# A change to a kernel

A Trainium2 kernel in raw Bass. Each change is traced through the code before it is run; then its result is given, and at the end why.

## The inputs

From the reference program:

~~~python
kernel_name = 'mk_decoder_postln_d2_seqx_r8_8e0897'
~~~

The reference program's inputs, by name, type and shape:

~~~text
x: float32 [4, 256, 256]
ctx_512: float32 [4, 512, 64]
L0_attn_Wq: float32 [256, 256]
L0_attn_Wk: float32 [256, 256]
L0_attn_Wv: float32 [256, 256]
L0_attn_Wo: float32 [256, 256]
L0_xattn_Wq: float32 [2048, 256]
L0_xattn_w_kc_q: float32 [16, 128, 192]
L0_xattn_w_kc_kv: float32 [16, 128, 64]
L0_xattn_W_qr: float32 [16, 192, 64]
L0_xattn_W_kr: float32 [16, 64, 64]
L0_xattn_Wo: float32 [256, 2048]
L0_ffn_gate_w: float32 [8, 256]
L0_ffn_w13: float32 [8, 512, 256]
L0_ffn_w2: float32 [8, 256, 256]
L0_ffn_sw1: float32 [256, 256]
L0_ffn_sw2: float32 [256, 256]
L0_ffn_sw3: float32 [256, 256]
L0_ffn_expert_bias: float32 [8]
L1_attn_w_qkv: float32 [768, 256]
L1_attn_q_norm_w: float32 [256]
L1_attn_k_norm_w: float32 [256]
L1_attn_w_o: float32 [256, 256]
L1_xattn_Wq: float32 [2048, 256]
L1_xattn_w_kc_q: float32 [16, 128, 192]
L1_xattn_w_kc_kv: float32 [16, 128, 64]
L1_xattn_W_qr: float32 [16, 192, 64]
L1_xattn_W_kr: float32 [16, 64, 64]
L1_xattn_Wo: float32 [256, 2048]
L1_ffn_gate_w: float32 [32, 256]
L1_ffn_Wg: float32 [32, 256, 96]
L1_ffn_Wu: float32 [32, 256, 96]
L1_ffn_Wd: float32 [32, 96, 256]
L1_ffn_cWg: float32 [16, 256, 128]
L1_ffn_cWu: float32 [16, 256, 128]
L1_ffn_cWd: float32 [16, 128, 256]
~~~

## The kernel

This version passes the check below. Parts that the changes do not touch are left out, as marked.

~~~python
from contextlib import ExitStack
import numpy as np
# ... lines 3 to 8 stand in the diff
ALU = mybir.AluOpType
ACT = mybir.ActivationFunctionType
AX = mybir.AxisListType
P = 128
B, S, D = 4, 256, 256
NT = B * S // P
DC = D // P
L, DK = 512, 64
KC = L // P
H, K, DQ = 16, 128, 192
NPAIR = H // 2
UNITS = B * NPAIR * 2 * 2
E0, HID = 8, 256
BLK, QB = 32, 8
NH1, HD1, WIN = 16, 16, 128
# ... lines 24 to 42 stand in the diff
        ident = at(16, P)
        identb = at(16.5, P, BF16)
        small = at(17, 7 * 256)
        KV = at(24, B * KC * 2 * DK, pattern="p (n c d) -> p n c d", c=2, d=DK)
        KVT = at(32, B * L, pattern="p (b l) -> p b l", b=B)
        QT = at(40, NPAIR * B * S, pattern="p (g s) -> p g s", g=NPAIR)
        PW = at(72, NPAIR * D, pattern="p (g n) -> p g n", g=NPAIR)
        PR = [at(80 + 2 * i, L) for i in range(4)]
        PT = [at(88 + 8 * i, 4 * 2 * S, pattern="p (k h s) -> p k h s", k=KC, h=2) for i in range(2)]
        AR = 104
        cols = [0]
        def col(n):
            cols[0] += n
            return small[:, cols[0] - n:cols[0]]
        stats, aggr = col(6), col(2 * NT).rearrange("p (t c) -> p t c", c=2)
        vareps, rstd, mhalf = col(NT), col(NT), col(1)
        nmax, esum, rinv = col(8), col(8), col(8)
        ld = {}
        def load(eng, name, dst, src):
            ld[name] = sem("ld_" + name) if name not in ld else ld[name]
            eng.dma_start(dst, src).then_inc(ld[name], 16)
        def declare(*names):
            for n in names:
                ld[n] = sem("ld_" + n)
        declare("x", "xT", "a0qk", "a0v", "a0o", "kv", "kvtab", "ident", "x0fold", "x0proj")
        s_identb = sem("identb_ready")
        s_const = sem("const_ready")
        o_ready, y_added, var_ready, rstd_ready = sem("out_ready"), sem("y_added"), sem("var_ready"), sem("rstd_ready")
        xn_ready, xTp_ready, xT_ready = sem("xn_ready"), sem("xTp_ready"), sem("xT_ready")
        dve_step, act_step, pool_step = sem("dve_step"), sem("act_step"), sem("pool_step")
# ... lines 73 to 77 left out
        a0_qk, a0_qk_ev, a0_v, a0_v_ev = sem("a0_qk"), sem("a0_qk_ev"), sem("a0_v"), sem("a0_v_ev")
        a0_s, a0_max, a0_exp, a0_nrm = sem("a0_scores"), sem("a0_max"), sem("a0_exp"), sem("a0_normed")
        a0_t, a0_t_ev, a0_av, a0_o_ev = sem("a0_probsT"), sem("a0_probsT_ev"), sem("a0_av"), sem("a0_out_ev")
        kv_rot, kvt_mm, kvt_ev = sem("kv_rotated"), sem("kvT_psum"), sem("kvT_ready")
        fold_mm, fold_ev = sem("fold_psum"), sem("fold_ready")
        x_q, x_qev, x_rope = sem("q_psum"), sem("q_ready"), sem("q_rotated")
        x_s, x_max, x_exp, x_nrm = sem("scores"), sem("neg_max"), sem("probs"), sem("probs_normed")
        x_rec, x_t, x_tev_a, x_tev_d = sem("sum_recip"), sem("probsT_psum"), sem("probsT_even"), sem("probsT_odd")
        x_pv, x_ctx = sem("context_psum"), sem("context_ready")
        s_out = sem("out_stored")
        raw_ld = [sem(f"raw_loaded{i}") for i in range(3)]
        q_a, q_c, q_d = sem("q_exponents"), sem("q_rounded"), sem("q_clipped")
        declare("sw", "sw2", "gate", "route", "a1w", "a1tab", "a1n", "x1proj", "x1fold", "x1q", "x1tab")
        f_log, f_sig, f_hot = sem("f_logits"), sem("f_scores"), sem("f_onehots")
        f_wt, f_wt_ev = sem("f_wT_psum"), sem("f_wT_ready")
        f_up, f_silu, f_sh = sem("f_shared_psum"), sem("f_shared_silu"), sem("f_shared_ready")
        f_mr, f_mr_ev, f_qt, f_qt_ev = sem("f_mask_psum"), sem("f_mask_ready"), sem("f_tokT_psum"), sem("f_tokT_ready")
        f_qm, f_h, f_hs, f_hh = sem("f_masked_ready"), sem("f_hidden_psum"), sem("f_hidden_silu"), sem("f_hidden_ready")
        f_ht, f_ht_ev, f_hm = sem("f_hidT_psum"), sem("f_hidT_ready"), sem("f_hid_masked")
        a1_qkv, a1_sq, a1_v, a1_rs = sem("a1_qkv"), sem("a1_squares"), sem("a1_values"), sem("a1_rms")
        a1_qh, a1_ra, a1_qp, a1_tp, a1_tev = sem("a1_scaled"), sem("a1_cos"), sem("a1_rotated"), sem("a1_qkT"), sem("a1_qkT_ready")
        a1_pad, a1_s, a1_mx, a1_ex = sem("a1_padding"), sem("a1_scores"), sem("a1_neg_max"), sem("a1_probs")
        a1_sm, a1_rc, a1_nm, a1_t = sem("a1_masked"), sem("a1_recip"), sem("a1_normed"), sem("a1_probsT")
        a1_te_d, a1_te_a, a1_pv = sem("a1_probsT_first"), sem("a1_probsT_second"), sem("a1_pv")
# ... lines 102 to 107 stand in the diff
        wv0 = at(AR + 4, DC * D, pattern="p (c n) -> p c n", c=DC)
        wo0 = at(AR + 6, DC * D, pattern="p (c n) -> p c n", c=DC)
        qk = at(40, NT * 512, pattern="p (t n) -> p t n", t=NT)
        vT = at(56, DC * B * S, pattern="p (c s) -> p c s", c=DC)
        oT0 = at(64, DC * B * S, pattern="p (c s) -> p c s", c=DC)
        A0 = [at(80 + 2 * i, DC * D, pattern="p (m f) -> p m f", m=DC) for i in range(2)]
        AT0 = [at(84 + 2 * i, DC * D, pattern="p (c e) -> p c e", c=DC) for i in range(2)]
        a0nm, a0sum, a0rec = (col(2 * B).rearrange("p (b m) -> p b m", m=2) for _ in range(3))
# ... lines 116 to 131 left out
        FOLDS0, FOLDS1 = 14, 28
# ... lines 133 to 144 left out
        QM = [at(160 + 16 * i, E0 * DC * 512, BF16, "p (e c s) -> p e c s", e=E0, c=DC) for i in range(2)]
        HM = [at(kb, E0 * DC * 512, BF16, "p (e c s) -> p e c s", e=E0, c=DC) for kb in (112, 160, 176, 136)]
# ... lines 147 to 185 left out
        U1 = 12 * B
# ... lines 187 to 192 left out
        W2 = at(104, 2 * NPAIR * 3 * DK, pattern="p (v g c d) -> p v g c d", v=2, g=NPAIR, c=3)
        AQ = at(164, DC * H * DQ, pattern="p (c n) -> p c n", c=DC)
        qtab = at(128, 2 * 3 * S, pattern="p (v c s) -> p v c s", v=2, c=3)
        QR = [at(80 + 12 * i, 3 * 2 * 512, pattern="p (c v s) -> p c v s", c=3, v=2) for i in range(2)]
        BLOCKS = [(4 * I1, 4 * k) for k in range(E1 // 4)] + [(4 * IC1, 4 * k) for k in range(C1 // 4)]
        NB = len(BLOCKS)
# ... lines 199 to 211 stand in the diff
            load(sp, "xT", XT, a["xT"])
            load(sp, "a0qk", wqk, a["a0_wqk"])
            load(sp, "a0v", wv0, a["a0_wv"])
            load(sp, "x", X, a["x"])
            load(sp, "ident", ident, a["ident"])
            load(sp, "kv", kvraw, a["kv"])
            load(sp, "kvtab", kvtab, a["kvtab"])
            load(sp, "a0o", wo0, a["a0_wo"])
            for dst, name in ((wqr_0[0:64], "x0_wqr"), (wkr_0[0:64], "x0_wkr"), (kcqa_0, "x0_kcqa"),
                              (kcqb_0[0:64], "x0_kcqb"), (wq_0, "x0_wq")):
                load(sp, "x0fold", dst, a[name])
            for dst, name in ((kckv_0, "x0_kckv"), (wo_0, "x0_wo")):
                load(sp, "x0proj", dst, a[name])
# ... lines 225 to 230 left out
            sp.wait_ge(o_ready, NT)
            sp.wait_ge(kv_rot, 2)
            load(sp, "sw2", sw2T, a["f0_sw2"])
            for k in range(NW8):
                if k == 0:
                    sp.wait_ge(fold_ev, FOLDS0)
# ... lines 237 to 239 left out
            sp.wait_ge(o_ready, 2 * NT)
            load(sp, "a1n", nw1, a["a1_norm"])
            load(sp, "a1tab", rope1, a["a1_rope"])
# ... lines 243 to 245 left out
            load(sp, "a1tab", mask1, a["a1_mask"])
            load(sp, "a1w", wqkv, a["a1_wqkv"])
            load(sp, "a1w", wo1, a["a1_wo"])
            sp.wait_ge(o_ready, 3 * NT)
            for dst, name in ((kckv_1, "x1_kckv"), (wo_1, "x1_wo")):
                load(sp, "x1proj", dst, a[name])
            for dst, name in ((wqr_1, "x1_wqr"), (wkr_1, "x1_wkr")):
# ... lines 253 to 285 stand in the diff
                    if g >= 2:
                        pe.wait_ge(xT_ready, g - 1)
                    for c in range(DC):
                        mm = pe.transpose(ps[4 + t % 2][:, c * P:(c + 1) * P], X[:, t, c * P:(c + 1) * P], ident)
                    mm.then_inc(xTp_ready, 1)
                for t in range(NT):
                    g = NT * n + t
                    if g >= 2:
                        pe.wait_ge(y_added, g - 1)
                    product(t, ps[2 + t % 2][:, 0:D]).then_inc(o_ready, 1)
                    if t >= 2 and not last:
                        transposes(t - 2)
                if not last:
                    transposes(NT - 2)
                    transposes(NT - 1)
# ... lines 301 to 372 left out
            def fold_layer0():
# ... lines 374 to 380 left out
                pe.wait_ge(kvt_ev, B)
                for q0, n in ((0, P), (P, DQ - P)):
                    for g in range(2):
# ... lines 384 to 387 left out
                        mm.then_inc(fold_mm, 1)
                for g in range(2):
# ... lines 390 to 395 left out
                    mm.then_inc(fold_mm, 1)
                for c in range(DC):
                    for g in range(2):
# ... lines 399 to 403 left out
                        mm.then_inc(fold_mm, 1)
                pe.wait_ge(ld["x0proj"], 32)
                fold_outputs(bank, kckv_0, wo_0)
            def fold_outputs(bank, kckv, wo):
                for g in range(NPAIR // 2):
# ... lines 409 to 414 left out
                    mm.then_inc(fold_mm, 1)
            def queries_layer0():
                for half in range(2):
                    pe.wait_ge(xT_ready, NT * 0 + 4 * half + 4)
                    for p in range(NPAIR):
# ... lines 420 to 422 left out
                        if k == 0:
                            pe.wait_ge(fold_ev, FOLDS0)
# ... lines 425 to 428 left out
            def cross_attention(lay):
                u0, g0 = UNITS * lay, UNITS // 4 * lay
                for i in range(UNITS + 6):
                    if i < UNITS:
                        g, qt, hh = i // 4, i // 2 % 2, i % 2
                        b, p = g // NPAIR, g % NPAIR
                        if i == 0:
                            pe.wait_ge(x_qev, 16 * lay + 16)
                            pe.wait_ge(kvt_ev, B)
# ... lines 438 to 462 left out
            def cross_attention_out(lay):
                def product(t, bank):
                    pe.wait_ge(x_ctx, UNITS // 4 * lay + NPAIR * (t // 2 + 1))
# ... lines 466 to 469 left out
            def experts_layer0():
                pe.wait_ge(xT_ready, 2 * NT)
# ... lines 472 to 562 left out
            def window_attention():
# ... lines 564 to 573 left out
                for t in range(NT):
                    pe.wait_ge(xT_ready, 2 * NT + t + 1)
# ... lines 576 to 584 left out
                    mm.then_inc(a1_qkv, 1)
# ... lines 586 to 660 left out
            def fold_layer1():
# ... lines 662 to 667 left out
                pe.wait_ge(a1_at_ev, B)
                pe.wait_ge(a1_ao, B)
                fold_outputs(bank, kckv_1, wo_1)
                pe.wait_ge(ld["x1fold"], 32)
                for g in range(NPAIR // 2):
                    for v in range(2):
# ... lines 674 to 680 left out
                        mm.then_inc(fold_mm, 1)
                pe.wait_ge(ld["x1q"], 32)
                for h in range(H):
# ... lines 684 to 687 left out
                    mm.then_inc(fold_mm, 1)
            def queries_layer1():
                def narrow(k):
                    p = k % NPAIR
                    pe.wait_ge(x_rope, 3 * k + 3)
                    if k == 0:
                        pe.wait_ge(xT_ready, 4 * NT)
                    if k >= 2:
                        pe.wait_ge(x_qev, 16 + k - 1)
                    dst, src = ps[4 + k % 2], QR[k % 2]
# ... lines 698 to 705 left out
                for k in range(16):
                    half, p = k // NPAIR, k % NPAIR
                    if p == 0:
                        pe.wait_ge(xT_ready, 3 * NT + 4 * half + 4)
                    if k == 0:
                        pe.wait_ge(fold_ev, FOLDS0 + FOLDS1)
                    for ch in range(3):
# ... lines 713 to 715 left out
                        for c in range(DC):
                            mm = pe.matmul(ps[q % 4][:, :], AQ[:, c, (3 * p + ch) * P:(3 * p + ch + 1) * P],
                                           XT[:, c, half * 512:(half + 1) * 512], start=c == 0, stop=c == DC - 1)
                        mm.then_inc(x_q1, 1)
# ... lines 720 to 722 left out
            def experts_layer1():
                pe.wait_ge(xT_ready, 5 * NT)
                for t in range(NT):
                    for c in range(DC):
                        mm = pe.matmul(ps[6][:, t * E1:(t + 1) * E1], XT[:, c, t * P:(t + 1) * P], gate1[:, c, :],
                                       start=c == 0, stop=c == DC - 1)
                mm.then_inc(e_log, 1)
                for w in range(UF + 2):
# ... lines 731 to 745 stand in the diff
                        wd = BLOCKS[j // 4 % NB][0]
                        pe.wait_ge(e_a, j + 1)
                        if j >= 2:
                            pe.wait_ge(e_t_ev, j - 1)
                        for c in range(wd // P):
                            mm = pe.transpose(ps[4 + j % 2][:, c * P:(c + 1) * P], ab1[j % 2][:, c * P:(c + 1) * P], ident)
                        mm.then_inc(e_t, 1)
                    j = w - 2
# ... lines 754 to 760 stand in the diff
                            pe.wait_ge(e_sig, 1)
                        if j == 4 * NB:
# ... lines 763 to 797 stand in the diff
            def step(ins):
                link(dve, dve_step, "dve", ins)
            def output_and_layernorm(n):
                def normalise(t):
                    g = NT * n + t
                    dve.wait_ge(rstd_ready, g + 1)
                    dve.tensor_scalar(X[:, t, :], X[:, t, :], aggr[:, t, 0:1], rstd[:, t:t + 1],
                                      ALU.subtract, ALU.mult).then_inc(xn_ready, 1)
                for t in range(NT):
                    g = NT * n + t
                    if g == 0:
                        dve.wait_ge(ld["x"], 16)
                    dve.wait_ge(o_ready, g + 1)
                    dve.tensor_tensor(X[:, t, :], ps[2 + t % 2][:, 0:D], X[:, t, :], ALU.add).then_inc(y_added, 1)
                    dve.wait_ge(y_added, g + 1)
                    step(dve.bn_stats(stats, X[:, t, :]))
                    dve.bn_aggr(aggr[:, t, :], stats).then_inc(var_ready, 1)
                    dve.wait_ge(var_ready, g + 1)
                    if t >= 1:
                        normalise(t - 1)
                normalise(NT - 1)
            def channel_attention():
# ... lines 820 to 822 left out
                def neg_max(b):
# ... lines 824 to 826 left out
                    dve.tensor_scalar(a0nm[:, b, :], a0nm[:, b, :], SC0, None, ALU.mult).then_inc(a0_max, 1)
                neg_max(0)
                neg_max(1)
                for b in range(B):
                    dve.wait_ge(a0_exp, b + 1)
                    step(dve.reciprocal(a0rec[:, b, :], a0sum[:, b, :]))
                    for m in range(DC):
                        last = dve.tensor_scalar(A0[b % 2][:, m, :], A0[b % 2][:, m, :], a0rec[:, b, m:m + 1], None, ALU.mult)
                    last.then_inc(a0_nrm, 1)
# ... lines 836 to 843 left out
            def fold_layer0():
                f = [0]
                def copy(dst, parts=P):
                    dve.wait_ge(fold_mm, f[0] + 1)
# ... lines 848 to 907 left out
            def experts_layer0():
# ... lines 909 to 912 left out
                for t in range(NT):
                    last = dve.max(max0[:, t, :], choice0[:, t, :])
                step(last)
                for t in range(NT):
                    last = dve.max_index(idx0[:, t, :], max0[:, t, :], choice0[:, t, :])
                step(last)
                step(dve.tensor_copy(pick0[:, :, 0:2], idx0[:, :, 0:2]))
                for j in range(2):
                    last = dve.tensor_tensor(hot0[:, j, :, :], iota[:, 0:E0].unsqueeze(1).to_broadcast([P, NT, E0]),
# ... lines 922 to 924 left out
                for j in range(2):
                    last = dve.tensor_tensor(prod0[:, j, :, :], hot0[:, j, :, :], score0, ALU.mult)
# ... lines 927 to 937 left out
                def piece(n):
                    return q8[:, n // 2, 2 * (n % 2):2 * (n % 2) + 2, :].rearrange("p t d -> p (t d)")
                for n in range(9):
                    k = NW8 + n
                    if n < 8:
# ... lines 943 to 946 left out
                        for t in range(2):
                            last = dve.tensor_scalar(rawq[k % 2][:, t * D:(t + 1) * D], X[:, t0 + t, :],
# ... lines 949 to 955 left out
                def masked(s):
# ... lines 957 to 962 left out
                    for e in range(E0):
                        last = dve.tensor_tensor(QM[s % 2][:, e, :, :], qT8[:, s, :, :],
                                                 mrow[:, j * E0 + e:j * E0 + e + 1, h * 512:(h + 1) * 512].to_broadcast([P, DC, 512]),
                                                 ALU.mult)
                    last.then_inc(f_qm, 1)
                def hidden_masked(s):
# ... lines 969 to 971 left out
                    for e in range(E0):
                        last = dve.tensor_tensor(HM[s][:, e, :, :], qT8[:, s, :, :],
                                                 mrow[:, j * E0 + e:j * E0 + e + 1, h * 512:(h + 1) * 512].to_broadcast([P, DC, 512]),
                                                 ALU.mult)
                    last.then_inc(f_hm, 1)
# ... lines 977 to 979 left out
                for w in range(16):
# ... lines 981 to 984 left out
                    dve.tensor_tensor(rawq[k % 2][:, (w % 2) * D:(w % 2 + 1) * D], ps[w % 2][:, D:2 * D], sg0[w % 2][:, 0:D],
                                      ALU.mult).then_inc(f_hh, 1)
# ... lines 987 to 999 left out
            def window_attention():
# ... lines 1001 to 1004 left out
                for t in range(NT):
# ... lines 1006 to 1008 left out
                    for a2 in range(2):
                        last = dve.scalar_tensor_tensor(qh[t % 2][:, a2 * D:(a2 + 1) * D], ps[2 * (t % 2)][:, a2 * D:(a2 + 1) * D],
                                                        rs1[:, t, a2:a2 + 1], nw1[:, a2, :], ALU.mult, ALU.mult)
                    last.then_inc(a1_qh, 1)
                    dve.wait_ge(a1_qh, t + 1)
                    src = qh[t % 2].rearrange("p (h d) -> p h d", d=HD1)
                    rot = rb.rearrange("p (h d) -> p h d", d=HD1)
                    for lo, hi in ((0, hf), (hf, 0)):
                        last = dve.tensor_tensor(rot[:, :, lo:lo + hf], src[:, :, hi:hi + hf],
# ... lines 1018 to 1025 left out
                for n in range(U1 + 4):
                    if n < U1:
# ... lines 1028 to 1036 left out
                        dve.tensor_tensor(sm, ps[n % 3][:, :].rearrange("p (g w) -> p g w", g=g),
                                          m.unsqueeze(1).to_broadcast([P, g, w]), ALU.add).then_inc(a1_sm, 1)
                        dve.wait_ge(a1_sm, n + 1)
                        step(dve.tensor_reduce(mx1[n % 3][:, 0:g], sm, AX.X, ALU.max, negate=True))
                        dve.tensor_scalar(mx1[n % 3][:, 0:g], mx1[n % 3][:, 0:g], SC1, None, ALU.mult).then_inc(a1_mx, 1)
# ... lines 1042 to 1054 left out
            def fold_layer1():
                f = FOLDS0
                def copy(f, dst, src):
                    dve.wait_ge(fold_mm, f + 1)
                    dve.tensor_copy(dst, src).then_inc(fold_ev, 1)
# ... lines 1060 to 1069 left out
            def rotated_queries():
                dve.wait_ge(ld["x1tab"], 16)
                for k in range(16):
                    if k >= 2:
                        dve.wait_ge(x_q2, k - 1)
                    for ch in range(3):
                        q = 3 * k + ch
                        dve.wait_ge(x_q1, q + 1)
                        for v in range(2):
                            last = dve.tensor_tensor(QR[k % 2][:, ch, v, :].rearrange("p (b s) -> p b s", b=2),
                                                     ps[q % 4][:, :].rearrange("p (b s) -> p b s", b=2),
                                                     qtab[:, v, ch, :].unsqueeze(1).to_broadcast([P, 2, S]), ALU.mult)
                        last.then_inc(x_rope, 1)
            def experts_layer1():
# ... lines 1084 to 1086 left out
                dve.tensor_tensor(lg1, lg, red1.unsqueeze(2).to_broadcast([P, NT, E1]), ALU.subtract).then_inc(e_cent, 1)
                dve.wait_ge(e_sig, 1)
                for t in range(NT):
                    last = dve.max(max1[:, t, :], score1[:, t, :])
                step(last)
                for t in range(NT):
                    last = dve.max_index(idx1[:, t, :], max1[:, t, :], score1[:, t, :])
# ... lines 1094 to 1109 left out
                pairs = cw1.rearrange("p t (c g) -> p t c g", g=2)
                step(dve.tensor_tensor(cws1, pairs[:, :, :, 0], pairs[:, :, :, 1], ALU.add))
                step(dve.tensor_scalar(cws1, cws1, 0.05, None, ALU.mult))
                for w in range(UF):
                    n, t = w // 4, 4 * (w // (4 * NB)) + w % 4
                    wd, e0 = BLOCKS[n % NB]
                    cw = cw1 if n % NB < E1 // 4 else cws1
                    dve.wait_ge(e_silu, w + 1)
                    if w >= 2:
                        dve.wait_ge(e_t, w - 1)
                    for e in range(4):
                        o = slice(e * wd // 4, (e + 1) * wd // 4)
# ... lines 1122 to 1179 stand in the diff
            def channel_attention():
                for t in range(NT):
                    act.wait_ge(a0_qk, t + 1)
                    act.activation(qk[:, t, :], ps[t % 2][:, :], ACT.Copy).then_inc(a0_qk_ev, 1)
                def exps(b):
                    act.wait_ge(a0_max, b + 1)
                    if b >= 2:
                        act.wait_ge(a0_t, b - 1)
                    for m in range(DC):
                        last = act.activation(A0[b % 2][:, m, :], ps[4 + b % 2][:, m * D:(m + 1) * D], ACT.Exp,
                                              bias=a0nm[:, b, m:m + 1], scale=SC0, accum_out=a0sum[:, b, m:m + 1])
                    last.then_inc(a0_exp, 1)
                exps(0)
                exps(1)
                for b in range(B):
# ... lines 1195 to 1197 left out
                    act.activation(oT0[:, :, b * S:(b + 1) * S],
                                   ps[b % 2][:, :].rearrange("p (m s) -> p m s", m=DC), ACT.Copy).then_inc(a0_o_ev, 1)
            def queries():
                for k in range(16):
                    act.wait_ge(x_q, k + 1)
                    act.activation(QT[:, k % NPAIR, (k // NPAIR) * 512:(k // NPAIR + 1) * 512], ps[k % 4][:, :],
                                   ACT.Copy).then_inc(x_qev, 1)
            def cross_attention(lay):
                u0, g0 = UNITS * lay, UNITS // 4 * lay
                for i in range(UNITS + 6):
# ... lines 1208 to 1223 left out
                    if v >= 0 and v % 4 == 3 and v < UNITS:
# ... lines 1225 to 1227 left out
                        act.activation(QT[:, p, b * S:(b + 1) * S], ps[5 + g % 2][:, 0:S], ACT.Copy).then_inc(x_ctx, 1)
            def experts_layer0():
# ... lines 1230 to 1245 left out
                def turned(s, done, bank, ev):
                    act.wait_ge(done, s + 1)
                    act.activation(qT8[:, s, :, :], ps[bank + s % 2][:, :].bitcast(BF16).rearrange("p (c t) -> p c t", c=DC),
                                   ACT.Copy).then_inc(ev, 1)
# ... lines 1250 to 1264 left out
            def window_attention():
                for t in range(NT):
                    act.wait_ge(a1_qkv, t + 1)
                    for a2 in range(2):
                        last = act.activation(junk[:, a2 * D:(a2 + 1) * D], ps[2 * (t % 2)][:, a2 * D:(a2 + 1) * D], ACT.Square,
                                              accum_out=ss1[:, t, a2:a2 + 1])
                    last.then_inc(a1_sq, 1)
                    act.activation(V1[:, t, :], ps[2 * (t % 2) + 1][:, 0:D], ACT.Copy).then_inc(a1_v, 1)
                    act.wait_ge(a1_sq, t + 1)
                    for j in ([t - 2] if t < NT - 1 else [t - 2, t - 1, t]):
                        if j >= 0:
                            act.wait_ge(a1_tp, j + 1)
                            for a2, dst in enumerate((qT1, kT1)):
                                last = act.activation(dst[:, :, j * P:(j + 1) * P],
                                                      ps[4 + 2 * (j % 2) + a2][:, :].rearrange("p (c s) -> p c s", c=4), ACT.Copy)
                            last.then_inc(a1_tev, 1)
# ... lines 1281 to 1284 left out
                for n in range(U1 + 6):
                    if n < U1:
# ... lines 1287 to 1292 left out
                        for c in range(g):
                            last = act.activation(pr1[n % 3][:, c * w:(c + 1) * w], sm1[n % 3][:, c * w:(c + 1) * w], ACT.Exp,
                                                  bias=mx1[n % 3][:, c:c + 1], scale=SC1, accum_out=es1[n % 3][:, c:c + 1])
                        last.then_inc(a1_ex, 1)
                    j = n - 3
                    if 0 <= j < U1 and j // 4 % 3 != 0:
# ... lines 1299 to 1301 left out
                        act.activation(pt1[j % 3].rearrange("p c s -> p (c s)"), ps[3 + j % 2][:, :], ACT.Copy).then_inc(a1_te_a, 1)
                    if n >= 17 and (n - 17) % 12 == 0:
# ... lines 1304 to 1307 left out
                        act.activation(ao1[b % 2], ps[5 + b % 2][:, :], ACT.Copy).then_inc(a1_ao, 1)
                    if n >= 19 and (n - 19) % 12 == 0:
                        batch_outT((n - 19) // 12)
                batch_outT(B - 1)
            def narrow_queries():
                for k in range(16):
# ... lines 1314 to 1319 stand in the diff
                act.activation(score1.rearrange("p t e -> p (t e)"), ps[6][:, 0:NT * E1], ACT.Sigmoid).then_inc(e_sig, 1)
                act.activation(rw1.rearrange("p t e -> p (t e)"), lg1.rearrange("p t e -> p (t e)"), ACT.Exp).then_inc(e_exp, 1)
                for w in range(UF + 1):
                    if w < UF:
                        wd = BLOCKS[w // 4 % NB][0]
                        act.wait_ge(e_gu, w + 1)
                        if w >= 2:
                            act.wait_ge(e_a, w - 1)
                        act.activation(sg1[w % 2][:, 0:wd], ps[w % 2][:, 0:wd], ACT.Silu).then_inc(e_silu, 1)
                    j = w - 1
                    if j >= 0:
                        wd = BLOCKS[j // 4 % NB][0]
# ... lines 1332 to 1360 stand in the diff
            def step(ins):
# ... lines 1362 to 1371 stand in the diff
                def by_batch(v, d0, d1):
                    return v.rearrange("p (b k) d -> p b k d", b=B)[:, :, :, d0:d1]
                def table(i, d0, d1):
                    return kvtab[:, i:i + 1, :, d0:d1].to_broadcast([P, B, KC, d1 - d0])
                hf = DK // 2
                pool.tensor_tensor(by_batch(KV[:, :, 0, :], 0, DK), by_batch(kvraw, 0, DK), table(0, 0, DK), ALU.mult)
                pool.tensor_tensor(by_batch(kvtmp, 0, hf), by_batch(kvraw, hf, DK), table(1, 0, hf), ALU.mult)
                step(pool.tensor_tensor(by_batch(kvtmp, hf, DK), by_batch(kvraw, 0, hf), table(1, hf, DK), ALU.mult))
                pool.tensor_tensor(KV[:, :, 1, :], KV[:, :, 0, :], kvtmp, ALU.add).then_inc(kv_rot, 1)
                pool.wait_ge(kv_rot, 1)
                pool.tensor_copy(KV[:, :, 0, :], KV[:, :, 1, :]).then_inc(kv_rot, 1)
            def cross_attention(lay):
                u0 = UNITS * lay
                for i in range(UNITS):
# ... lines 1386 to 1391 stand in the diff
                ex = expo[k % 2]
                if part in (None, 0):
                    pool.wait_ge(q_a, k + 1)
                    step(pool.tensor_scalar(ex, ex, 1.5 * 2.0 ** 20, 1.0, ALU.mult, ALU.mult))
                if part in (None, 1):
                    step(pool.tensor_tensor(rnd[0], ex, src, ALU.add))
                if part in (None, 2):
                    if k >= 2:
                        pool.wait_ge(q_d, k - 1)
                    pool.tensor_tensor(rnd[1][k % 2], rnd[0], ex, ALU.subtract).then_inc(q_c, 1)
# ... lines 1402 to 1406 left out
            def window_attention():
                pool.wait_ge(o_ready, 3 * NT)
# ... lines 1409 to 1411 left out
                for t in range(NT):
                    pool.wait_ge(a1_sq, t + 1)
                    step(pool.tensor_scalar(sse1[:, t, :], ss1[:, t, :], 1.0 / D, RMS_EPS, ALU.mult, ALU.add))
                    pool.tensor_tensor(rs1[:, t, :], sse1[:, t, :], mhalf2, ALU.pow).then_inc(a1_rs, 1)
# ... lines 1416 to 1418 left out
                    pool.tensor_tensor(ra[t % 2].rearrange("p (h d) -> p h d", d=HD1),
                                       qh[t % 2].rearrange("p (h d) -> p h d", d=HD1),
                                       rope1[:, 0, t % 2:t % 2 + 1, :].to_broadcast([P, 32, HD1]), ALU.mult).then_inc(a1_ra, 1)
                for n in range(U1):
                    g = 4 if n // 4 % 3 == 0 else 2
                    pool.wait_ge(a1_rc, n + 1)
                    v = pr1[n % 3].rearrange("p (g w) -> p g w", g=g)
                    pool.tensor_tensor(v, v, rc1[n % 3][:, 0:g].unsqueeze(2).to_broadcast([P, g, 512 // g]), ALU.mult)\
                        .then_inc(a1_nm, 1)
            pool.memset(mhalf2, -0.5)
            step(pool.memset(mhalf, -0.5))
            pool.wait_ge(ld["ident"], 16)
# ... lines 1431 to 1455 stand in the diff
        w = np.asarray(w)
        return np.ascontiguousarray(w.reshape(w.shape[0] // n, n, w.shape[1]).transpose(1, 0, 2))
    def T(w):
        return np.asarray(w).T
    def rope(length, dim, pairs):
        inv = (f(1.0) / f(10000.0) ** (np.arange(0, dim, 2, dtype=f) / f(dim))).astype(f)
# ... lines 1462 to 1514 left out
    o["x1_tab"] = np.ascontiguousarray(np.stack([np.tile(c.T, (2, 1)), np.tile(turned, (2, 1))])
                                       .reshape(2, 3, P, S).transpose(2, 0, 1, 3))
    def blocks(g, u, d):
        e, _, n = np.asarray(g).shape
# ... lines 1519 to 1537 left out
~~~

## The check

Each version is built for the chip and then run in the instruction-level simulator with its race detector on. The run must end, and the outputs must be finite and agree with the reference within bounds. A version can fail by a data race, a semaphore race, a deadlock, NaN or inf, wrong values, a read of memory that it has not written, or a refusal by the build. The simulator fills memory that was never written with NaN and refuses most reads of bytes that still belong to an earlier tile. The race detector takes semaphore waits and drains, with what follows from them, as order. Queue order serves between TensorE's matmuls and transposes, except in the row-tile case below; on another engine it does not order a compute instruction's write after an earlier compute instruction's read, whatever the distance. It also counts as data races, when nothing orders them, two engines on one PSUM bank and 32-partition quadrant, reads included; two matmuls from different row tiles of one tiling mode into one bank and quadrant; and two Pool instructions in which different Q7 cores both read or both write the same 16 partitions, the cores being counted from each operand's start partition. A wait on an engine's compute instruction covers its earlier compute instructions. Most reads of SBUF or PSUM bytes last written under another tensor's name are refused, padding included.

## Change 1, to the kernel above

~~~diff
--- before.py
+++ after.py
@@ -3,6 +3,7 @@
 import concourse.bass as bass
 from concourse import mybir
 F32 = mybir.dt.float32
+F32R = mybir.dt.float32r
 BF16 = mybir.dt.bfloat16
 I32 = mybir.dt.int32
 U32 = mybir.dt.uint32
@@ -24,19 +25,26 @@
 E1, I1, C1, IC1 = 32, 96, 16, 128
 HB = (E1 * I1 + C1 * IC1) // 512
 LN_EPS, RMS_EPS = 1e-5, 1e-6
-STAGES = 6
-DEV = []
+SUBLAYERS = 6
 def program(nc, a, out):
     ctx = ExitStack()
     with ctx:
-        mem = ctx.enter_context(nc.sbuf_tensor("mem", [P, 204 * 256], F32))
+        taken = [0]
+        def buffer(kb, n, dt):
+            taken[0] += 1
+            with ExitStack() as place:
+                if kb:
+                    place.enter_context(nc.sbuf_tensor(f"below{taken[0]}", [P, int(kb * 256)], F32))
+                t = place.enter_context(nc.sbuf_tensor(f"buffer{taken[0]}_at_{int(kb * 1024)}", [P, n], dt))
+            return t[:, :]
         ps = [ctx.enter_context(nc.psum_tensor(f"ps{i}", [P, 512], F32)) for i in range(8)]
         def sem(name):
             return ctx.enter_context(nc.semaphore(name))
         def at(kb, n, dt=F32, pattern=None, **k):
-            words = n if dt != BF16 else n // 2
-            v = mem[:, int(kb * 256):int(kb * 256) + words]
-            v = v if dt == F32 else v.bitcast(dt)
+            v = buffer(kb, n, dt)
+            return v.rearrange(pattern, **k) if pattern else v
+        def rat(kb, n, pattern=None, **k):
+            v = buffer(kb, n, F32R)
             return v.rearrange(pattern, **k) if pattern else v
         X = at(0, NT * D, pattern="p (t d) -> p t d", t=NT)
         XT = at(8, DC * B * S, pattern="p (c s) -> p c s", c=DC)
@@ -102,6 +110,7 @@
         a1_ao, a1_at, a1_at_ev = sem("a1_out_ready"), sem("a1_outT"), sem("a1_outT_ready")
         x_q1, x_q2 = sem("q_wide_psum"), sem("q_narrow_psum")
         e_log, e_sig, e_cent, e_exp, e_cw = sem("e_logits"), sem("e_scores"), sem("e_centred"), sem("e_exps"), sem("e_weights")
+        e_xlo, e_whi, e_wlo, e_t_hi = sem("e_tokens_low"), sem("e_weights_high"), sem("e_weights_low"), sem("e_actT_high")
         ring_ld = [sem(f"ring_loaded{i}") for i in range(4)]
         e_gu, e_silu, e_a, e_t, e_t_ev, e_dn = sem("e_up"), sem("e_silu"), sem("e_act"), sem("e_actT"), sem("e_actT_ready"), sem("e_down")
         wqk = at(AR, DC * 512, pattern="p (c n) -> p c n", c=DC)
@@ -199,13 +208,16 @@
         RING = [136, 148, 188, 116]
         UF = NT * NB
         sg1, ab1 = [at(40 + 2 * i, 512) for i in range(2)], [at(44 + 2 * i, 512) for i in range(2)]
-        abT = [at(48 + 2 * i, 512) for i in range(3)]
-        score1, lg1, cw1, rw1, eq1 = (at(54 + i, NT * E1, pattern="p (t e) -> p t e", e=E1) for i in range(5))
-        cws1 = at(59, NT * C1, pattern="p (t e) -> p t e", e=C1)
-        max1 = at(60, NT * 8, pattern="p (t e) -> p t e", e=8)
-        idx1 = at(60.5, NT * 8).bitcast(U32).rearrange("p (t e) -> p t e", e=8)
-        pick1 = at(61, NT * 4, pattern="p (t k) -> p t k", k=4)
-        red1, den1 = at(61.5, NT), at(61.75, NT)
+        abTh, abTl = ([rat(48 + 2 * i + 6 * v, 512) for i in range(3)] for v in range(2))
+        XTh, XTl = (rat(24 + 8 * v, DC * B * S, "p (c s) -> p c s", c=DC) for v in range(2))
+        WH, WL = [160, 64, 88], [172, 76, 100]
+        WPIECE = 3
+        score1, lg1, cw1, rw1, eq1 = (at(128 + i, NT * E1, pattern="p (t e) -> p t e", e=E1) for i in range(5))
+        cws1 = at(133, NT * C1, pattern="p (t e) -> p t e", e=C1)
+        max1 = at(134, NT * 8, pattern="p (t e) -> p t e", e=8)
+        idx1 = at(134.5, NT * 8).bitcast(U32).rearrange("p (t e) -> p t e", e=8)
+        pick1 = at(135, NT * 4, pattern="p (t k) -> p t k", k=4)
+        red1, den1 = at(135.5, NT), at(135.75, NT)
         block = ctx.enter_context(nc.Block())
         @block.sync
         def _(sp):
@@ -253,33 +265,25 @@
                 load(sp, "x1fold", dst, a[name])
             for dst, name in ((wq_1, "x1_wq"), (kcq_1, "x1_kcq")):
                 load(sp, "x1q", dst, a[name])
-            def fin():
-                for t in range(NT):
-                    sp.wait_ge(xn_ready, NT * (STAGES - 1) + t + 1)
-                    sp.dma_start(out[:, t, :], X[:, t, :]).then_inc(s_out, 16)
-                sp.wait_ge(s_out, 16 * NT)
-            if STAGES > 3:
-                sp.wait_ge(a1_qkv, NT)
-                load(sp, "x1tab", qtab, a["x1_tab"])
-                if STAGES < 6:
-                    return fin()
-                for n in range(2 * NB):
-                    w, k = BLOCKS[n % NB][0], n % NB
-                    if n == 0:
-                        sp.wait_ge(fold_mm, FOLDS0 + FOLDS1)
-                        sp.wait_ge(o_ready, 4 * NT)
-                    if n >= 4:
-                        sp.wait_ge(e_dn, 4 * (n - 3))
-                    src = a["f1_we"][k] if k < E1 // 4 else a["f1_wc"][k - E1 // 4]
-                    sp.dma_start(at(RING[n % 4], 6 * w), src).then_inc(ring_ld[n % 4], 16)
+            sp.wait_ge(a1_qkv, NT)
+            load(sp, "x1tab", qtab, a["x1_tab"])
+            for n in range(2 * NB):
+                w, k = BLOCKS[n % NB][0], n % NB
+                if n == 0:
+                    sp.wait_ge(fold_mm, FOLDS0 + FOLDS1)
+                    sp.wait_ge(o_ready, 4 * NT)
+                if n >= 4:
+                    sp.wait_ge(e_wlo, WPIECE * (n - 3))
+                src = a["f1_we"][k] if k < E1 // 4 else a["f1_wc"][k - E1 // 4]
+                sp.dma_start(at(RING[n % 4], 6 * w), src).then_inc(ring_ld[n % 4], 16)
             for t in range(NT):
-                sp.wait_ge(xn_ready, NT * (STAGES - 1) + t + 1)
+                sp.wait_ge(xn_ready, NT * (SUBLAYERS - 1) + t + 1)
                 sp.dma_start(out[:, t, :], X[:, t, :]).then_inc(s_out, 16)
             sp.wait_ge(s_out, 16 * NT)
         @block.tensor
         def _(pe):
             def output_and_layernorm(n, product, ready=None):
-                last = n == STAGES - 1
+                last = n == SUBLAYERS - 1
                 def transposes(t):
                     g = NT * n + t
                     pe.wait_ge(xn_ready, g + 1)
@@ -731,15 +735,20 @@
                     if w < UF:
                         n, t = w // 4, 4 * (w // (4 * NB)) + w % 4
                         wd = BLOCKS[n % NB][0]
-                        slot = at(RING[n % 4], 4 * wd, pattern="p (a c n) -> p a c n", a=2, c=DC)
+                        wh, wl = (rat(v[n % 3], 4 * wd, "p (a c n) -> p a c n", a=2, c=DC) for v in (WH, WL))
+                        if w == 0:
+                            pe.wait_ge(e_xlo, NT)
                         if w % 4 == 0:
-                            pe.wait_ge(ring_ld[n % 4], 16 * (n // 4 + 1))
+                            pe.wait_ge(e_wlo, WPIECE * (n + 1))
                         if w >= 2:
                             pe.wait_ge(e_a, w - 1)
                         for a2 in range(2):
+                            dst = ps[2 * a2 + w % 2][:, 0:wd]
                             for c in range(DC):
-                                mm = pe.matmul(ps[2 * a2 + w % 2][:, 0:wd], XT[:, c, t * P:(t + 1) * P], slot[:, a2, c, :],
-                                               start=c == 0, stop=c == DC - 1)
+                                xh, xl = XTh[:, c, t * P:(t + 1) * P], XTl[:, c, t * P:(t + 1) * P]
+                                pe.matmul(dst, xh, wh[:, a2, c, :], start=c == 0, stop=False)
+                                pe.matmul(dst, xh, wl[:, a2, c, :], start=False, stop=False)
+                                mm = pe.matmul(dst, xl, wh[:, a2, c, :], start=False, stop=c == DC - 1)
                         mm.then_inc(e_gu, 1)
                     j = w - 1
                     if 0 <= j < UF:
@@ -754,7 +763,7 @@
                     if 0 <= j < UF:
                         n, half, tt = j // 4, j // (4 * NB), j % 4
                         k, wd = n % NB, BLOCKS[n % NB][0]
-                        slot = at(RING[n % 4] + 4 * wd / 256, 2 * wd, pattern="p (c o) -> p c o", o=D)
+                        wh, wl = (rat(v[n % 3] + 4 * wd / 256, 2 * wd, "p (c o) -> p c o", o=D) for v in (WH, WL))
                         pe.wait_ge(e_t_ev, j + 1)
                         if j == 0:
                             pe.wait_ge(e_cent, 1)
@@ -763,35 +772,28 @@
                             pe.wait_ge(y_added, 5 * NT + 4)
                         dst = ps[6 + tt // 2][:, (tt % 2) * D:(tt % 2 + 1) * D]
                         for c in range(wd // P):
-                            mm = pe.matmul(dst, abT[j % 3][:, c * P:(c + 1) * P], slot[:, c, :],
-                                           start=k == 0 and c == 0 and tt % 2 == 0, stop=k == NB - 1 and c == wd // P - 1,
+                            ah, al = abTh[j % 3][:, c * P:(c + 1) * P], abTl[j % 3][:, c * P:(c + 1) * P]
+                            pe.matmul(dst, ah, wh[:, c, :], start=k == 0 and c == 0 and tt % 2 == 0, stop=False,
+                                      skip_group_check=True)
+                            pe.matmul(dst, ah, wl[:, c, :], start=False, stop=False, skip_group_check=True)
+                            mm = pe.matmul(dst, al, wh[:, c, :], start=False, stop=k == NB - 1 and c == wd // P - 1,
                                            skip_group_check=True)
                         mm.then_inc(e_dn, 1)
             channel_attention()
             context_transposed()
             fold_layer0()
             output_and_layernorm(0, channel_attention_out)
-            if STAGES == 1:
-                return
             queries_layer0()
             cross_attention(0)
             output_and_layernorm(1, cross_attention_out(0))
-            if STAGES == 2:
-                return
             experts_layer0()
             output_and_layernorm(2, experts_layer0_out)
-            if STAGES == 3:
-                return
             window_attention()
             output_and_layernorm(3, window_attention_out)
-            if STAGES == 4:
-                return
             fold_layer1()
             queries_layer1()
             cross_attention(1)
             output_and_layernorm(4, cross_attention_out(1))
-            if STAGES == 5:
-                return
             experts_layer1()
         @block.vector
         def _(dve):
@@ -1122,58 +1124,59 @@
                         last = dve.scalar_tensor_tensor(ab1[w % 2][:, o], ps[2 + w % 2][:, o], cw[:, t, e0 + e:e0 + e + 1],
                                                         sg1[w % 2][:, o], ALU.mult, ALU.mult)
                     last.then_inc(e_a, 1)
+                    if w >= 1:
+                        low_part(w - 1)
                     if w == 4 * NB + 1:
                         final_layernorm(range(4))
+                low_part(UF - 1)
                 final_layernorm(range(4, NT))
+            def low_part(j):
+                wd = BLOCKS[j // 4 % NB][0]
+                dve.wait_ge(e_t_hi, j + 1)
+                dve.tensor_tensor(abTl[j % 3][:, 0:wd], ps[4 + j % 2][:, 0:wd], abTh[j % 3][:, 0:wd].bitcast(F32), ALU.subtract)\
+                   .then_inc(e_t_ev, 1)
             def final_layernorm(tiles):
                 for t in tiles:
-                    g = NT * (STAGES - 1) + t
+                    g = NT * (SUBLAYERS - 1) + t
                     dve.wait_ge(e_dn, 4 * NB * (t // 4 + 1) - (2 if t % 4 < 2 else 0))
                     dve.tensor_tensor(X[:, t, :], ps[6 + t % 4 // 2][:, (t % 2) * D:(t % 2 + 1) * D], X[:, t, :], ALU.add)\
                        .then_inc(y_added, 1)
                 for t in tiles:
-                    g = NT * (STAGES - 1) + t
+                    g = NT * (SUBLAYERS - 1) + t
                     dve.wait_ge(y_added, g + 1)
                     step(dve.bn_stats(stats, X[:, t, :]))
                     dve.bn_aggr(aggr[:, t, :], stats).then_inc(var_ready, 1)
                     dve.wait_ge(var_ready, g + 1)
                 for t in tiles:
-                    dve.wait_ge(rstd_ready, NT * (STAGES - 1) + t + 1)
+                    dve.wait_ge(rstd_ready, NT * (SUBLAYERS - 1) + t + 1)
                     dve.tensor_scalar(X[:, t, :], X[:, t, :], aggr[:, t, 0:1], rstd[:, t:t + 1],
                                       ALU.subtract, ALU.mult).then_inc(xn_ready, 1)
             channel_attention()
             context_transposed()
             fold_layer0()
             output_and_layernorm(0)
-            if STAGES == 1:
-                return
             cross_attention(0)
             output_and_layernorm(1)
-            if STAGES == 2:
-                return
             experts_layer0()
             output_and_layernorm(2)
-            if STAGES == 3:
-                return
             window_attention()
             output_and_layernorm(3)
-            if STAGES == 4:
-                return
             fold_layer1()
             rotated_queries()
             cross_attention(1)
             output_and_layernorm(4)
-            if STAGES == 5:
-                return
             experts_layer1()
         @block.scalar
         def _(act):
             def output_and_layernorm(n):
-                if n == STAGES - 1:
+                if n == SUBLAYERS - 1:
                     return
                 for t in range(NT):
                     g = NT * n + t
                     act.wait_ge(xTp_ready, g + 1)
+                    if n == 4:
+                        act.activation(XTh[:, :, t * P:(t + 1) * P],
+                                       ps[4 + t % 2][:, 0:D].rearrange("p (c s) -> p c s", c=DC), ACT.Copy)
                     act.activation(XT[:, :, t * P:(t + 1) * P],
                                    ps[4 + t % 2][:, 0:D].rearrange("p (c s) -> p c s", c=DC), ACT.Copy)\
                        .then_inc(xT_ready, 1)
@@ -1314,6 +1317,16 @@
                     act.wait_ge(x_q2, k + 1)
                     act.activation(QT[:, k % NPAIR, (k // NPAIR) * 512:(k // NPAIR + 1) * 512], ps[4 + k % 2][:, :],
                                    ACT.Copy).then_inc(x_qev, 1)
+            def weights_high(n, part):
+                size = 6 * BLOCKS[n % NB][0] // WPIECE
+                if part == 0:
+                    act.wait_ge(ring_ld[n % 4], 16 * (n // 4 + 1))
+                    if n == 0:
+                        act.wait_ge(x_q1, 48)
+                    if n >= 3:
+                        act.wait_ge(e_dn, 4 * (n - 2))
+                act.activation(rat(WH[n % 3], 3 * size)[:, part * size:(part + 1) * size],
+                               at(RING[n % 4], 3 * size)[:, part * size:(part + 1) * size], ACT.Copy).then_inc(e_whi, 1)
             def experts_layer1():
                 act.wait_ge(e_log, 1)
                 act.wait_ge(e_cent, 1)
@@ -1332,29 +1345,23 @@
                         act.wait_ge(e_t, j + 1)
                         if j >= 3:
                             act.wait_ge(e_dn, j - 2)
-                        act.activation(abT[j % 3][:, 0:wd], ps[4 + j % 2][:, 0:wd], ACT.Copy).then_inc(e_t_ev, 1)
+                        act.activation(abTh[j % 3][:, 0:wd], ps[4 + j % 2][:, 0:wd], ACT.Copy).then_inc(e_t_hi, 1)
+                    if w % 4 < WPIECE and w // 4 + 1 < 2 * NB:
+                        weights_high(w // 4 + 1, w % 4)
             channel_attention()
             output_and_layernorm(0)
-            if STAGES == 1:
-                return
             queries()
             cross_attention(0)
             output_and_layernorm(1)
-            if STAGES == 2:
-                return
             experts_layer0()
             output_and_layernorm(2)
-            if STAGES == 3:
-                return
             window_attention()
             output_and_layernorm(3)
-            if STAGES == 4:
-                return
             narrow_queries()
+            for part in range(WPIECE):
+                weights_high(0, part)
             cross_attention(1)
             output_and_layernorm(4)
-            if STAGES == 5:
-                return
             experts_layer1()
         @block.gpsimd
         def _(pool):
@@ -1362,10 +1369,26 @@
                 link(pool, pool_step, "pool", ins)
             def output_and_layernorm(n):
                 for t in range(NT):
-                    g = NT * n + t
-                    pool.wait_ge(var_ready, g + 1)
-                    step(pool.tensor_scalar(vareps[:, t:t + 1], aggr[:, t, 1:2], 1.0, LN_EPS, ALU.mult, ALU.add))
-                    pool.tensor_tensor(rstd[:, t:t + 1], vareps[:, t:t + 1], mhalf, ALU.pow).then_inc(rstd_ready, 1)
+                    rstd_of(NT * n + t, t)
+                    if n == 4 and t >= 3:
+                        tokens_low(t - 3)
+                if n == 4:
+                    for t in range(NT - 3, NT):
+                        tokens_low(t)
+            def rstd_of(g, t):
+                pool.wait_ge(var_ready, g + 1)
+                step(pool.tensor_scalar(vareps[:, t:t + 1], aggr[:, t, 1:2], 1.0, LN_EPS, ALU.mult, ALU.add))
+                pool.tensor_tensor(rstd[:, t:t + 1], vareps[:, t:t + 1], mhalf, ALU.pow).then_inc(rstd_ready, 1)
+            def tokens_low(t):
+                cols = slice(t * P, (t + 1) * P)
+                pool.wait_ge(xT_ready, 4 * NT + t + 1)
+                pool.tensor_tensor(XTl[:, :, cols], XT[:, :, cols], XTh[:, :, cols].bitcast(F32), ALU.subtract).then_inc(e_xlo, 1)
+            def weights_low(n, part):
+                size = 6 * BLOCKS[n % NB][0] // WPIECE
+                o = slice(part * size, (part + 1) * size)
+                pool.wait_ge(e_whi, WPIECE * n + part + 1)
+                pool.tensor_tensor(rat(WL[n % 3], 3 * size)[:, o], at(RING[n % 4], 3 * size)[:, o],
+                                   rat(WH[n % 3], 3 * size)[:, o].bitcast(F32), ALU.subtract).then_inc(e_wlo, 1)
             def rotate_context():
                 pool.wait_ge(ld["kv"], 16)
                 pool.wait_ge(ld["kvtab"], 16)
@@ -1386,6 +1409,8 @@
                     pool.wait_ge(x_rec, u0 + i + 1)
                     pool.tensor_scalar(PR[i % 4], PR[i % 4], rinv[:, i % 8:i % 8 + 1], 1.0, ALU.mult, ALU.mult)\
                         .then_inc(x_nrm, 1)
+                    if lay == 1 and i in (16, 24, 32):
+                        weights_low(0, i // 8 - 2)
                     if lay == 0 and i % 5 in (2, 3, 4) and i // 5 < NW8:
                         rounded(i // 5, rawq[i // 5 % 3], rnd_w, i % 5 - 2)
             def rounded(k, src, rnd, part=None):
@@ -1431,25 +1456,22 @@
             pool.tensor_copy(identb, ident).then_inc(s_identb, 1)
             rotate_context()
             output_and_layernorm(0)
-            if STAGES == 1:
-                return
             cross_attention(0)
             output_and_layernorm(1)
-            if STAGES == 2:
-                return
             experts_layer0()
             output_and_layernorm(2)
-            if STAGES == 3:
-                return
             window_attention()
             output_and_layernorm(3)
-            if STAGES == 4:
-                return
             cross_attention(1)
             output_and_layernorm(4)
-            if STAGES == 5:
-                return
-            output_and_layernorm(5)
+            for n in range(1, 2 * NB):
+                for part in range(WPIECE):
+                    weights_low(n, part)
+                    if n == NB + 1 and part == 0:
+                        for t in range(4):
+                            rstd_of(5 * NT + t, t)
+            for t in range(4, NT):
+                rstd_of(5 * NT + t, t)
 def layouts(i):
     f = np.float32
     def rows(w, n=P):
~~~

### Trace

1. The hunks in order.
- `F32R` is added; `STAGES` becomes `SUBLAYERS`.
- The single tensor `mem` is removed. `buffer` makes a fresh named tensor `buffer{taken}_at_{...}` at every call, placed above a temporary filler; `at` and the new `rat` (F32R) both call it.
- New semaphores: `e_xlo`, `e_whi`, `e_wlo`, `e_t_hi`.
- `abT` becomes `abTh`, `abTl` (48 to 60 KiB); new `XTh`, `XTl` (24, 32), `WH`, `WL`; the routing tensors move to 128 to 136.
- SP: the ring reload waits on `e_wlo` instead of `e_dn`.
- PE: up and down products become three F32R matmuls each, on `rat` views; waits on `e_xlo`, `e_wlo`.
- DVE: `low_part` writes `abTl` and now increments `e_t_ev`.
- ACT: copies into `XTh`; `weights_high`; the `abTh` copy increments `e_t_hi`.
- Pool: `rstd_of`, `tokens_low`, `weights_low`; the last layer's `rstd_of` calls move into the weight loop.

2. Placement and space. Inside `buffer`, the filler of `int(kb * 256)` words and the tensor both enter the ExitStack `place`, which closes before `return t[:, :]`, so the address is kb KiB above the allocator's base and tensors may overlap. The highest printed slot is `RING` 188 plus `6 * 512` words = 12 KiB, ending at 200 KiB. `WL[0]` ends at 184 and `WL[2]` at 112. The old `mem` was 204 KiB, so no printed buffer exceeds it. Whether the builder accepts use of a tensor after its context has closed is not in the printed lines, and the Trainium skill does not say.

3. Block counts. `BLOCKS` has 8 entries of width `4 * 96` = 384 and 4 of width `4 * 128` = 512. So `NB` = 12, `UF` = 96, and n runs over 0 to 23. `size` is 768 or 1024 words; `3 * size` equals `6 * w`, the size SP loads.

4. Operand legality. Pool's new operands `XTl`, `XT`, `XTh`, `WL`, ring and `WH` are all SBUF, start at partition 0 and span 128 partitions, so each Q7 core keeps its own 16. `low_part` has one PSUM input and one SBUF input; the Trainium skill, "PSUM — Partial Sum Buffer", allows VectorE one PSUM tensor input. All F32R tensors are written by engines as F32R; the ring DMA keeps an F32 destination, so it does not cast. Matmul outputs stay at 384, 512 or 256 columns, inside one bank. The printed lines show no illegal operand.

5. Names: who writes the ring bytes? With `mem`, every `at` call was a view of one tensor. Now `taken[0] += 1` gives each call its own name. SP writes `sp.dma_start(at(RING[n % 4], 6 * w), src)`, which for n = 0 is a tensor `buffer{k}_at_139264`. ACT reads `at(RING[n % 4], 3 * size)[:, part * size:(part + 1) * size]` in `weights_high`, a second call and so `buffer{m}_at_139264` with m different from k. For n = 0, part = 0 it reads words 0 to 767 at 136 KiB. No instruction writes them under name m. Does any line pass the SP tensor on to ACT? None does: each engine block calls `at` itself. The check refuses most reads of bytes last written under another tensor's name, this ACT copy among them, so this read is refused on every schedule.

6. The same pattern elsewhere. `weights_low` reads the ring through a third `at` call, and reads `rat(WH[n % 3], 3 * size)` under a name that differs from the three names ACT wrote, one per part. PE's `wh, wl` are fresh `rat` calls at each w and j. All are later than the read of step 5, since `weights_low(0, 0)` waits for `e_whi` 1 and PE waits for `e_wlo` 3. `XTh`, `XTl`, `abTh`, `abTl` are created once and are written and read under one name.

7. When is step 5 reached? `weights_high(0, 0)` follows `narrow_queries()` on ACT and precedes `cross_attention(1)`. It waits for `ring_ld[0]` 16, whose DMA waits for `fold_mm` 42 and `o_ready` 32, both incremented by PE before `queries_layer1`. It waits for `x_q1` 48; the loop gives 16 × 3 = 48. Both waits can be met. Part 0 writes 160 to 163 KiB and part 1 163 to 166; part 1 overlaps `AQ` at 164, whose last matmul reads are covered by `x_q1` 48.

8. Could an earlier read fail by name? Tensors of layers 0 to 3 that overlap, such as `qk` and `QT` at 40 or `PR`, `A0`, `QR` at 80, are printed as written before they are read under their own names. Lines 116 to 192 and much of those layers are left out, so any deliberate aliasing there cannot be traced. An earlier hit would be the same kind of refusal.

9. `XTh` and `XTl` lie over `KV` (24 to 32) and `KVT` (32 to 40). ACT writes `XTh` after `xTp_ready` 33, a PE increment issued after the matmuls of `cross_attention(1)`, which covers PE's reads of both. `tokens_low(t)` waits for `xT_ready` `4 * NT + t + 1`, carried by the `XT` copy that follows the `XTh` copy on ACT; the wait covers the earlier instruction. PE waits for `e_xlo` 8, and Pool gives 5 + 3 = 8.

10. Weight slots. ACT writes `WH[n % 3]` for n = 3 after `e_dn` 4, the last down product of block 0 (j = 3). PE's earlier waits on `e_wlo` order Pool's reads too. Pool's write of `WL[n % 3]` follows `e_whi`, hence the same wait. `WL[2]` ends at 112, below `RING[3]` at 116. `WH[1]` (64 to 76) overlaps `QT` and `PW`, and is first written in `experts_layer1` after `e_log` 1. SP reloads slot 0 for n = 4 after `e_wlo` 3, which follows `e_whi` 3: both readers are done.

11. Progress. Block 3 is copied at w = 8, 9, 10 and needs `e_dn` 4, given by PE at w = 5. PE at w = 12 needs `e_wlo` 12, which those copies release. `low_part(j)` follows `e_a` for w = j + 1 and needs `e_t_hi` j + 1, from ACT's trip j + 1. The last values are `e_wlo` 72 and `e_t_ev` 96, both reached. `final_layernorm(range(4))` at w = 49 needs `rstd_ready` 41; Pool must first pass `weights_low(13, 0)`, needing `e_whi` 40, given at ACT's w = 48. No cycle shows.

12. PSUM banks 4 and 5. ACT reads, then DVE reads after `e_t_hi`; PE's transpose j waits for `e_t_ev` j − 1, now from DVE, covering both readers. `abTl[j % 3]` is rewritten after `e_t_hi` j + 1, which follows ACT's wait for `e_dn` j − 2. These accesses are ordered.

13. Weighing. The semaphore counts and slot reuse hold in the printed lines. The fault of step 5 is certain once simulation reaches `weights_high(0, 0)`: the ring bytes were written under SP's tensor name and are read under another. The repeats of step 6 come after it. A refusal by the build, over the closed tensor contexts or F32R, would come earlier but no printed line shows it. The expected failure is a refused read of memory that holds another tensor's data.

Verdict before the run: it reads memory that it has not written, or goes out of bounds (chance of passing: 6 in 100).

### Result

The version read memory that it had not written, or went out of bounds.

~~~text
RuntimeError: Attempt to read data for sbuf tensor buffer540_at_139264 (id: 1084) accessed memory that's potentially conflicting with
  - buffer131_at_139264 (line 38, 
~~~

## Trying a fix

Step 5 found this fault. The read tensor `buffer540_at_139264` fits ACT's first `at(RING[0], 2304)`: if the message's `buffer131` is SP's first ring call, SP's 24 calls, PE's 384 and one `rat(WH[0], ...)` lead to 540. Address 139264 is 136 KiB. The message is cut after `line 38,`. Step 6's repeats need mending too.

~~~diff
--- before.py
+++ after.py
@@ -30,6 +30,9 @@
     ctx = ExitStack()
     with ctx:
-        taken = [0]
+        taken, placed = [0], {}
         def buffer(kb, n, dt):
+            key = (kb, n, str(dt))
+            if key in placed:
+                return placed[key][:, :]
             taken[0] += 1
             with ExitStack() as place:
@@ -37,4 +40,5 @@
                     place.enter_context(nc.sbuf_tensor(f"below{taken[0]}", [P, int(kb * 256)], F32))
                 t = place.enter_context(nc.sbuf_tensor(f"buffer{taken[0]}_at_{int(kb * 1024)}", [P, n], dt))
+            placed[key] = t
             return t[:, :]
         ps = [ctx.enter_context(nc.psum_tensor(f"ps{i}", [P, 512], F32)) for i in range(8)]
@@ -736,5 +740,6 @@
                         n, t = w // 4, 4 * (w // (4 * NB)) + w % 4
                         wd = BLOCKS[n % NB][0]
-                        wh, wl = (rat(v[n % 3], 4 * wd, "p (a c n) -> p a c n", a=2, c=DC) for v in (WH, WL))
+                        wh, wl = (rat(v[n % 3], 6 * wd)[:, 0:4 * wd].rearrange("p (a c n) -> p a c n", a=2, c=DC)
+                                  for v in (WH, WL))
                         if w == 0:
                             pe.wait_ge(e_xlo, NT)
@@ -764,5 +769,6 @@
                         n, half, tt = j // 4, j // (4 * NB), j % 4
                         k, wd = n % NB, BLOCKS[n % NB][0]
-                        wh, wl = (rat(v[n % 3] + 4 * wd / 256, 2 * wd, "p (c o) -> p c o", o=D) for v in (WH, WL))
+                        wh, wl = (rat(v[n % 3], 6 * wd)[:, 4 * wd:6 * wd].rearrange("p (c o) -> p c o", o=D)
+                                  for v in (WH, WL))
                         pe.wait_ge(e_t_ev, j + 1)
                         if j == 0:
~~~

Calls with one place, size and type now share one tensor. SP, ACT and Pool all ask for 2304 or 3072 words of a ring slot, and PE slices the same whole `WH` and `WL` tensors that ACT and Pool write. A slot holding the other width is rewritten before it is read. Addresses and waits stay unchanged. The risks are a name clash in a left-out line, and a race or a value error in the F32R products that the refusal hid; the traced counts speak for a pass. Chance of passing: 82 in 100.

The patched version passed the check.

The run confirms that one tensor per place, size and type removes the refusal, and it shows no further fault; the patched version was not run on a chip. The naming is cured, but every address, instruction and wait stays, so the program does the same as before and only the check is quiet. No overlap is given up. The count to 540 assumes that left-out engine lines call no helper. No run tested the PE hunks alone.

## Why change 1 failed

The rule is the check's: most reads of bytes last written under another tensor's name are refused, this ACT copy included. Before the change every `at` call was a view of `mem`, so the ring's writer and readers shared one name.

Only the checker objects: `act.wait_ge(ring_ld[n % 4], 16 * (n // 4 + 1))` waits for the full 16. The Trainium skill, "DMA: Bandwidth & Descriptors", states that this count means the data has landed, and both names stand at the same address.

The trace in hindsight. Step 5 decided it, and its fault was the one reached. Step 1 says too much of Pool: only four of the last layer's eight `rstd_of` calls move into the weight loop, and the other four follow it. Step 8 overstates: the first write of `PR` is in left-out lines, and `QR` belongs to layer 4, not to layers 0 to 3. The repeats of step 6, Pool's third `at` name for the ring and the fresh `rat` names for `WH` and `WL` in ACT, Pool and PE, were not reached; the patched version has none of them. The doubts of steps 2 and 13 are settled: the build accepted tensors used after their context closed, and F32R. Step 9's claim that `xTp_ready` 33 covers PE's reads of `KV` and `KVT` rested on left-out lines; the passing run shows no race there.

To carry over. When a change replaces views of one SBUF tensor by a helper that allocates a named tensor per call, list every range of bytes that more than one call covers, at whatever start address, and check that each read uses the tensor name under which those bytes were last written.
